# A change to a kernel

A Trainium2 kernel in raw Bass. Each change is traced through the code before it is run; then its result is given, and at the end why.

## The inputs

The reference program's inputs, by name, type and shape:

~~~text
x: float32 [4, 512, 512]
ctx_1024: float32 [4, 512, 256]
mask_BxS2_bf1: bool [4, 512]
L0_xattn_Wq: float32 [128, 256]
L0_xattn_bq: float32 [128]
L0_xattn_Wk: float32 [128, 256]
L0_xattn_bk: float32 [128]
L0_ffn_gate_w: float32 [8, 512]
L0_ffn_expert_fc1: float32 [8, 352, 512]
L0_ffn_expert_fc2: float32 [8, 352, 512]
L0_ffn_expert_proj: float32 [8, 512, 352]
L0_ffn_shared_fc1: float32 [1408, 512]
L0_ffn_shared_fc2: float32 [1408, 512]
L0_ffn_shared_proj: float32 [512, 1408]
L0_ffn_shared_gate_w: float32 [1, 512]
L1_xattn_Wq: float32 [512, 2048]
L1_xattn_Wk: float32 [256, 1024]
L1_xattn_Wv: float32 [256, 1024]
L1_xattn_Wo: float32 [2048, 512]
L1_ffn_SU_ug: float32 [512]
L1_ffn_SU_dp: float32 [2048]
L1_ffn_Wscale_ug: float32 [4096]
L1_ffn_Wscale_dp: float32 [512]
L1_ffn_W_up: float32 [2048, 512]
L1_ffn_W_gate: float32 [2048, 512]
L1_ffn_W_down: float32 [512, 2048]
~~~

## The kernel

This version passes the check below. Parts that the changes do not touch are left out, as marked.

~~~python
from contextlib import ExitStack
import numpy as np
import concourse.bass as bass
from concourse import mybir
F32 = mybir.dt.float32
F32R = mybir.dt.float32r
U8 = mybir.dt.uint8
I32 = mybir.dt.int32
ALU = mybir.AluOpType
ACT = mybir.ActivationFunctionType
AX = mybir.AxisListType
P = 128
B, S, C = 4, 512, 512
# ... lines 14 to 16 left out
TT = S // P
KC = C // P
KV = CV // P
D = 128
E, F_MOE, F_SHARED = 8, 352, 1408
RG = E + 2
# ... lines 23 to 36 left out
    def link(self, ins):
        ins.then_inc(self.sem, 1)
        self.n += 1
        self.eng.wait_ge(self.sem, self.n)
# ... lines 41 to 45 left out
def f32(ap):
    return ap.bitcast(F32)
def product(pe, out, lhs, rhs, start, stop):
    (lh, ll), (rh, rl) = lhs, rhs
    pe.matmul(out, lh, rh, start=start, stop=False)
    pe.matmul(out, lh, rl, start=False, stop=False)
    return pe.matmul(out, ll, rh, start=False, stop=stop)
def ln_buffers(sb, sem, xn):
    R = Bag()
    R.xTh, R.xTl = sb("xT_hi", [P, KC, TOK], F32R), sb("xT_lo", [P, KC, TOK], F32R)
    R.stats = sb("ln_stats", [P, NT, 6], F32)
    R.mv = sb("ln_mean_var", [P, NT, 2], F32)
    R.veps = sb("ln_var_eps", [P, NT], F32)
    R.rstd = sb("ln_rstd", [P, NT], F32)
    R.mhalf = sb("ln_minus_half", [P, TT], F32)
    R.xn = xn
    R.chain = sem("ln_chain")
    R.stats_done = sem("ln_stats_done")
    R.pool_chain = sem("ln_pool_chain")
    R.rstd_ready = sem("ln_rstd_ready")
    R.xn_ready = sem("ln_xn_ready")
    R.xn_turned = sem("ln_xn_turned")
    R.hi_ready = sem("ln_hi_ready")
    R.xT_ready = sem("ln_xT_ready")
    return R
def ln_gpsimd(pool, R, shift=None):
    ch = Chain(pool, R.pool_chain)
# ... lines 73 to 77 left out
        last = pool.tensor_tensor(R.rstd[:, t], R.veps[:, t], R.mhalf[:], ALU.pow)
# ... lines 79 to 84 left out
def ln_vector(dve, R, x, dst, bank, stored=None):
    ch = Chain(dve, R.chain)
# ... lines 87 to 100 left out
    def low(t):
        dve.wait_ge(R.hi_ready, t + 1)
        hi, lo = dst(t)
        dve.tensor_tensor(lo, bank(t)[:].rearrange("p (k n) -> p k n", k=KC), f32(hi),
                          ALU.subtract).then_inc(R.xT_ready, 1)
# ... lines 106 to 113 left out
def ln_scalar(act, R, dst, bank):
    def high(t):
        act.wait_ge(R.xn_turned, t + 1)
        act.activation(dst(t)[0], bank(t)[:].rearrange("p (k n) -> p k n", k=KC), ACT.Copy).then_inc(R.hi_ready, 1)
    return high
def program(nc, io):
# ... lines 120 to 125 left out
    with ExitStack() as top:
        x = top.enter_context(nc.sbuf_tensor("x", [P, NT, C], F32))
        ident = top.enter_context(nc.sbuf_tensor("ident", [P, P], F32))
        G = Bag()
        G.x, G.ident, G.ident_t = x, ident[:], ident
# ... lines 131 to 144 left out
def scope(nc, ctx, name):
    def sb(n, shape, dt):
        return ctx.enter_context(nc.sbuf_tensor(f"{name}_{n}", shape, dt))
    def ps(n, cols=512):
        return ctx.enter_context(nc.psum_tensor(f"{name}_{n}", [P, cols], F32))
    def sem(n):
        return ctx.enter_context(nc.semaphore(f"{name}_{n}"))
# ... lines 152 to 154 left out
def channel_attention(nc, io, G):
    WD_LAG = 2
    with ExitStack() as ctx:
        sb, ps, sem = scope(nc, ctx, "ca")
        first_sem = sem("first")
        R = ln_buffers(sb, sem, xn=[sb(f"xn{i}", [P, C], F32) for i in range(2)])
        x, ident = G.x, G.ident
# ... lines 162 to 164 left out
        Ah, Al = ([sb(f"attnT_{n}{i}", [P, TT, S], F32R) for i in range(2)] for n in ("hi", "lo"))
# ... lines 166 to 169 left out
        prob = [sb(f"prob{i}", [P, S], F32) for i in range(NPROB)]
# ... lines 171 to 188 left out
        M = Bag()
        M.ident_loaded = sem("ident_loaded")
        M.small_loaded = sem("small_loaded")
        M.const_loaded = sem("const_loaded")
        M.w_hi = sem("w_hi")
        M.w_ready = sem("w_ready")
        M.ctx_hi = sem("ctx_hi")
        M.ctx_ready = sem("ctx_ready")
        M.had_ready = sem("had_ready")
        M.qk_done = sem("qk_done")
        M.qk_hi = sem("qk_hi")
        M.qk_ready = sem("qk_ready")
        M.s_done = sem("s_done")
        M.max_ready = sem("max_ready")
        M.exp_done = sem("exp_done")
        M.norm_ready = sem("norm_ready")
        M.a_turned = sem("a_turned")
        M.a_hi = sem("a_hi")
        M.a_ready = sem("a_ready")
        M.x_done = sem("x_done")
        M.x_added = sem("x_added")
        M.chain = sem("chain")
        M.wd_scaled = sem("wd_scaled")
        M.wd_hi = sem("wd_hi")
        M.wd_ready = sem("wd_ready")
        M.wd_done = sem("wd_done")
        M.wd_out = sem("wd_out")
# ... lines 216 to 218 left out
        with nc.Block() as block:
            @block.sync
            def _(sp):
# ... lines 222 to 228 left out
                sp.dma_start(G.ident_t[:], io["ident"]).then_inc(M.ident_loaded, 16)
# ... lines 230 to 249 left out
            def _(pool):
                rstd = ln_gpsimd(pool, R)
                def ctx_low(b):
# ... lines 253 to 255 left out
                    pool.tensor_tensor(ctxl[b % 2][:], ctxr[b % 2][:], f32(ctxh[b % 2][:]),
                                       ALU.subtract).then_inc(M.ctx_ready, 1)
# ... lines 258 to 260 left out
                def wd_low(n):
# ... lines 262 to 264 left out
                    pool.tensor_tensor(wdl[n % 2][:], wds[n % 2][:], f32(wdh[n % 2][:]),
                                       ALU.subtract).then_inc(M.wd_ready, 1)
# ... lines 267 to 282 left out
            def _(act):
                high = ln_scalar(act, R, xT_tile(R), lambda t: psT)
                def ctx_high(b):
# ... lines 286 to 288 left out
                    act.activation(ctxh[b % 2][:], ctxr[b % 2][:], ACT.Copy).then_inc(M.ctx_hi, 1)
# ... lines 290 to 302 left out
                def attn_high(i):
# ... lines 304 to 307 left out
                    act.activation(Ah[b % 2][:, :, tt * P:(tt + 1) * P], columns(psA), ACT.Copy).then_inc(M.a_hi, 1)
                def wd_high(n):
# ... lines 310 to 312 left out
                    act.activation(wdh[n % 2][:], wds[n % 2][:], ACT.Copy).then_inc(M.wd_hi, 1)
                def wd_out(n):
# ... lines 315 to 317 left out
                    act.activation(wdz[n % 2][:], psW[:], ACT.Copy).then_inc(M.wd_out, 1)
                act.wait_ge(M.small_loaded, 32)
                act.activation(wh[:], wr[:], ACT.Copy).then_inc(M.w_hi, 1)
# ... lines 321 to 325 left out
                for i in range(NF + WD_LAG):
# ... lines 327 to 337 left out
                    if i == 0:
                        act.wait_ge(M.const_loaded, 32)
                        act.activation(hadr[:], had[:], ACT.Copy).then_inc(M.had_ready, 1)
# ... lines 341 to 345 left out
            def _(dve):
                ch = Chain(dve, M.chain)
                stats, norm, low = ln_vector(dve, R, x, xT_tile(R), lambda t: psT)
                def qk_low(b):
                    for j in range(2):
                        dve.wait_ge(M.qk_hi, 2 * b + j + 1)
                        dve.scalar_tensor_tensor(out=qkl[b % 2][:, j, :], in0=psQ[j][:], scalar=bias[:, j:j + 1],
                                                 in1=f32(qkh[b % 2][:, j, :]), op0=ALU.add,
                                                 op1=ALU.subtract).then_inc(M.qk_ready, 1)
                def row_max(i):
                    dve.wait_ge(M.s_done, i + 1)
                    ch.link(dve.reduce_max(mx[:, i:i + 1], psS[i % 2][:], axis=AX.X))
                    dve.tensor_scalar(nmx[:, i:i + 1], mx[:, i:i + 1], -1.0, None, ALU.mult).then_inc(M.max_ready, 1)
                def normalise(i):
                    dve.wait_ge(M.exp_done, i + 1)
                    ch.link(dve.reciprocal(inv[:, i:i + 1], tot[:, i:i + 1]))
                    dve.tensor_scalar(prob[i % NPROB][:], prob[i % NPROB][:], inv[:, i:i + 1], None,
                                      ALU.mult).then_inc(M.norm_ready, 1)
                def attn_low(i):
                    b, tt = divmod(i, TT)
                    m = slice(tt * P, (tt + 1) * P)
                    dve.wait_ge(M.a_hi, i + 1)
                    dve.tensor_tensor(Al[b % 2][:, :, m], columns(psA), f32(Ah[b % 2][:, :, m]),
                                      ALU.subtract).then_inc(M.a_ready, 1)
# ... lines 370 to 373 left out
                def add_x(t):
                    dve.wait_ge(M.x_done, t + 1)
                    dve.tensor_tensor(x[:, t, :], psX[:], x[:, t, :], ALU.add).then_inc(M.x_added, 1)
                dve.wait_ge(M.w_hi, 1)
                dve.tensor_tensor(wl[:], wr[:], f32(wh[:]), ALU.subtract).then_inc(M.w_ready, 1)
                dve.wait_ge(M.ctx_hi, 1)
                dve.tensor_tensor(ctxl[0][:], ctxr[0][:], f32(ctxh[0][:]), ALU.subtract).then_inc(M.ctx_ready, 1)
# ... lines 381 to 408 left out
            def _(pe):
                turn_x = ln_tensor(pe, R, ident, lambda t: psT)
                def qk(b):
# ... lines 412 to 414 left out
                    for j in range(2):
                        for k in range(KV):
                            last = product(pe, psQ[j][:], (wh[:, j, k, :], wl[:, j, k, :]),
                                           (ctxh[b % 2][:, k, :], ctxl[b % 2][:, k, :]), k == 0, k == KV - 1)
                        last.then_inc(M.qk_done, 1)
                def scores(i):
# ... lines 421 to 424 left out
                    m = slice(mt * P, (mt + 1) * P)
                    hi, lo = qkh[b % 2], qkl[b % 2]
                    product(pe, psS[i % 2][:], (hi[:, 0, m], lo[:, 0, m]), (hi[:, 1, :], lo[:, 1, :]),
                            True, True).then_inc(M.s_done, 1)
                def turn(i):
# ... lines 430 to 432 left out
                    for k in range(TT):
                        last = pe.transpose(psA[:, k * P:(k + 1) * P], prob[i % NPROB][:, k * P:(k + 1) * P], ident)
# ... lines 435 to 442 left out
                def weighted(t):
# ... lines 444 to 449 left out
                    tok = slice(t * P, (t + 1) * P)
                    for k in range(KC):
                        last = product(pe, psX[:], (R.xTh[:, k, tok], R.xTl[:, k, tok]),
                                       (Ah[b % 2][:, k, :], Al[b % 2][:, k, :]), k == 0, k == KC - 1)
# ... lines 454 to 474 left out
def gated_ffn(nc, io, G, name, weights, down, NG, GC, LAST):
    moe = name == "moe"
    XN = 4 if moe else 2
    STEPS = B * GC
    COUNT_STEP = 7
    LINKS = 2
    with ExitStack() as ctx:
        sb, ps, sem = scope(nc, ctx, name)
        x, ident = G.x, G.ident
        raw = [sb(f"w_raw{j}", [P, WSLICE], F32) for j in range(GC)]
        whi = [sb(f"w_hi{j}", [P, WSLICE], F32R) for j in range(GC)]
        wlo = [sb(f"w_lo{j}", [P, WSLICE], F32R) for j in range(GC)]
        act_out = [sb(f"silu{i}", [P, S], F32) for i in range(2)]
        hhi = [sb(f"hidden_hi{i}", [P, S], F32R) for i in range(2)]
        hlo = [sb(f"hidden_lo{i}", [P, S], F32R) for i in range(2)]
        psG = [ps(f"ps_gate{i}") for i in range(2)]
        psU = [ps(f"ps_up{i}") for i in range(2)]
        psY = [ps(f"ps_y{i}") for i in range(TT)]
        xn = [sb(f"xn{i}", [P, C], F32) for i in range(XN)]
        R = ln_buffers(sb, sem, xn=xn)
        PAIRS, EARLY = NT // 2, 2
        M = Bag()
        M.w_hi = sem("w_hi")
        M.w_ready = sem("w_ready")
        M.gate_done = sem("gate_done")
        M.up_done = sem("up_done")
        M.silu_done = sem("silu_done")
        M.hidden_steps = sem("hidden_steps")
        M.hidden_ready = sem("hidden_ready")
        M.hidden_free = sem("hidden_free")
        M.y_added = sem("y_added")
        M.const_loaded = sem("const_loaded")
        M.stored = sem("stored")
        M.prep = sem("prep")
        M.prep_pool = sem("prep_pool")
        M.prep_pe = sem("prep_pe")
        M.prep_act = sem("prep_act")
        M.normed = sem("normed")
        M.flown = sem("flown")
        M.rot_done = sem("rot_done")
        M.rot_hi = sem("rot_hi")
        M.rot_ready = sem("rot_ready")
        M.fold_loaded = sem("fold_loaded")
        M.fold_stored = sem("fold_stored")
        M.now_ready = sem("now_ready")
        raw_loaded = [sem(f"raw_loaded{j}") for j in range(GC)]
# ... lines 521 to 527 stand in the diff
            tiles = consts[:, E * E + E:]
            sums = sb("sums", [P, 2, P], F32)
            sums_r = sb("sums_r", [P, 2, P], F32R)
            lg = sb("logits", [P, NT, RG], F32)
# ... lines 532 to 537 left out
            first = [sb(f"is_entry{k}", [P, NT, E], F32) for k in range(2)]
# ... lines 539 to 566 left out
        else:
# ... lines 568 to 574 left out
            now = sb("scales_now", [P, 2, GC], F32)
            uTh, uTl = sb("uT_hi", [P, KC, S], F32R), sb("uT_lo", [P, KC, S], F32R)
# ... lines 577 to 580 left out
        def ln_bank(t):
            if t < 2 * EARLY:
                return psY[t]
            return (psG, psU)[t % 2][0 if t // 2 == EARLY else 1]
        rot_bank = (psG[0], psU[0])
        def pair_columns(n):
            return slice(n * 2 * P, (n + 1) * 2 * P)
# ... lines 588 to 593 left out
        def groups(eng, body):
            body(0, GC, "first")
            if NG == 3:
                body(1, GC, "middle")
            else:
                with eng.Fori(1, NG - 1) as g:
                    body(g, GC, "middle")
            body(NG - 1, LAST, "last")
        with nc.Block() as block:
            @block.sync
            def _(sp):
                if moe:
                    sp.dma_start(gr[:], io["router"]).then_inc(M.const_loaded, 16)
# ... lines 607 to 612 left out
                def load_chunk(g, j):
                    if down is None:
                        sp.dma_start(raw[j][:], weights[g * GC + j]).then_inc(raw_loaded[j], 16)
                    else:
                        sp.dma_start(raw[j][:, 0:2 * C], weights[g * GC + j]).then_inc(raw_loaded[j], 16)
                        sp.dma_start(raw[j][:, 2 * C:], down[g * GC + j]).then_inc(raw_loaded[j], 16)
                for j in range(GC):
# ... lines 620 to 626 left out
                def refill(g, gc):
                    for j in range(gc):
                        sp.wait_ge(M.w_ready, ((g - 1) * GC + j + 1) * 3)
                        load_chunk(g, j)
                if NG == 3:
                    refill(1, GC)
                else:
                    with sp.Fori(1, NG - 1) as g:
                        refill(g, GC)
# ... lines 636 to 647 left out
            def _(pool):
# ... lines 649 to 651 left out
                if moe:
                    ch = Chain(pool, M.prep_pool)
                    had_v, fold_v = (d.rearrange("n p c -> p n c") for d in (G.had_dram, G.fold_dram))
                    for k in range(C // FOLD):
                        c = slice(k * FOLD, (k + 1) * FOLD)
# ... lines 657 to 660 left out
                        for st in range(4):
                            src = fold[st % 2][:].rearrange("p (a two b) c -> p a two (b c)", two=2, b=1 << st)
                            dst = fold[1 - st % 2][:].rearrange("p (a two b) c -> p a two (b c)", two=2, b=1 << st)
                            pool.tensor_tensor(dst[:, :, 0, :], src[:, :, 0, :], src[:, :, 1, :], ALU.add).then_inc(M.prep_pool, 1)
                            ch.n += 1
                            ch.link(pool.tensor_tensor(dst[:, :, 1, :], src[:, :, 0, :], src[:, :, 1, :], ALU.subtract))
                        pool.dma_start(fold_v[:, :, c], fold[0][:]).then_inc(M.fold_stored, 16)
                    pool.wait_ge(M.fold_stored, 16 * (C // FOLD))
                    ch.link(pool.memset(slots[:], 0))
# ... lines 670 to 688 left out
            def _(act):
                def split_hi(g, j):
                    act.wait_ge(raw_loaded[j], 16 * raw_parts * (g + 1))
                    for part in range(3):
                        c = slice(part * C, (part + 1) * C)
                        act.activation(whi[j][:, c], raw[j][:, c], ACT.Copy).then_inc(M.w_hi, 1)
                high = ln_scalar(act, R, ln_dst, ln_bank)
                def rot_high(n):
                    for half in range(2):
                        act.wait_ge(M.rot_done, 2 * n + half + 1)
                        act.activation(R.xTh[:, 2 * half:2 * half + 2, pair_columns(n)],
                                       rot_bank[half][:].rearrange("p (m n) -> p m n", m=2), ACT.Copy).then_inc(M.rot_hi, 1)
                def high_pair(n):
                    if not moe and n >= 2:
                        act.wait_ge(M.rot_done, 2 * (n - 1))
                    high(2 * n)
# ... lines 705 to 711 stand in the diff
                def norm_pair(n):
                    for t in (2 * n, 2 * n + 1):
                        if t % TT == 0:
                            act.wait_ge(R.rstd_ready, t // TT + 1)
# ... lines 716 to 728 left out
                    rot_high(1)
                split_hi(0, 1)
                if not moe:
# ... lines 732 to 740 stand in the diff
                        high_pair(turned_at(s))
                    if rotated_at(s) is not None:
                        rot_high(rotated_at(s))
# ... lines 744 to 750 stand in the diff
                        if s < gc - (GC - 2):
                            act.wait_ge(M.hidden_free, g * STEPS + s + 1)
                            split_hi(g, GC - 2 + s)
                        if b == B - 1 and j >= 2 and which != "last":
                            act.wait_ge(M.hidden_free, g * STEPS + s + 1)
                            split_hi(g + 1, j - 2)
                        act.wait_ge(M.gate_done, g * STEPS + s + 1)
                        act.wait_ge(M.hidden_ready, g * STEPS + s + 1)
                        if not moe and s == 0:
                            act.wait_ge(M.now_ready, g + 1)
# ... lines 761 to 769 stand in the diff
            def _(dve):
                def split_lo(g, j):
                    for part in range(3):
                        c = slice(part * C, (part + 1) * C)
                        dve.wait_ge(M.w_hi, (g * GC + j) * 3 + part + 1)
                        last = dve.tensor_tensor(wlo[j][:, c], raw[j][:, c], f32(whi[j][:, c]), ALU.subtract)
# ... lines 776 to 781 left out
                def scale_and_fly(t):
# ... lines 783 to 785 left out
                    def butterfly(dst, src, view):
                        src, dst = (v[:].rearrange(view, two=2, n=P) for v in (src, dst))
                        dve.tensor_tensor(dst[:, :, 0, :], src[:, :, 0, :], src[:, :, 1, :], ALU.add).then_inc(M.flown, 1)
                        fly.n += 1
                        return dve.tensor_tensor(dst[:, :, 1, :], src[:, :, 0, :], src[:, :, 1, :], ALU.subtract)
# ... lines 791 to 793 left out
                def rot_low(n):
                    for half in range(2):
                        dve.wait_ge(M.rot_hi, 2 * n + half + 1)
                        rows = (slice(None), slice(2 * half, 2 * half + 2), pair_columns(n))
                        dve.tensor_tensor(R.xTl[rows], rot_bank[half][:].rearrange("p (m n) -> p m n", m=2),
                                          f32(R.xTh[rows]), ALU.subtract).then_inc(M.rot_ready, 1)
                for t in range(TT):
                    stats(t)
# ... lines 802 to 812 stand in the diff
                        t = slice(4 * q, 4 * q + 4)
                        own = pr[:, t, :].unsqueeze(3).broadcast_to([P, 4, E, E])
                        other = pr[:, t, :].unsqueeze(2).broadcast_to([P, 4, E, E])
                        rt.link(dve.tensor_tensor(beats[:], other, own, ALU.is_gt))
                        rt.link(dve.tensor_tensor(ties[:], other, own, ALU.is_equal))
                        rt.link(dve.tensor_tensor(ties[:], ties[:], lower.unsqueeze(1).broadcast_to([P, 4, E, E]), ALU.mult))
                        rt.link(dve.tensor_tensor(beats[:], beats[:], ties[:], ALU.add))
                        rt.link(dve.reduce_sum(rank[:, t, :], beats[:], axis=AX.X))
                    def choose():
                        for k in range(2):
                            rt.link(dve.tensor_scalar(first[k][:], rank[:], float(k), None, ALU.is_equal))
                            rt.link(dve.tensor_tensor(scr[:], pr[:], first[k][:], ALU.mult))
                            rt.link(dve.reduce_sum(weight[k][:], scr[:], axis=AX.X))
                        dve.tensor_tensor(chosen[:], first[0][:], first[1][:], ALU.add).then_inc(M.routed, 1)
                    def count():
                        dve.wait_ge(M.counted, 1)
                        dve.tensor_copy(slot[:], psG[1][:, 0:NT * E].rearrange("p (t e) -> p t e", t=NT)).then_inc(M.routed, 1)
                        dve.tensor_copy(load[:], psU[1][:, 0:E]).then_inc(M.routed, 1)
                        dve.wait_ge(M.routed, 3)
                    def place_tiles():
# ... lines 833 to 837 left out
                        rt.link(dve.tensor_tensor(end[:], start[:], ntile[:], ALU.add))
# ... lines 839 to 843 left out
                        rt.link(dve.tensor_tensor(slot[:], slot[:], start[:].unsqueeze(1).broadcast_to([P, NT, E]), ALU.add))
                    def place_entries(k):
                        rt.link(dve.tensor_tensor(scr[:], slot[:], first[k][:], ALU.mult))
                        rt.link(dve.reduce_sum(posf[k][:], scr[:], axis=AX.X))
                        rt.link(dve.tensor_copy(pos[k][:], posf[k][:]))
                        rt.link(dve.tensor_scalar(low7[:], pos[k][:], P - 1, None, ALU.bitwise_and))
                        rt.link(dve.tensor_scalar(high[:], pos[k][:], P.bit_length() - 1, None, ALU.logical_shift_right))
                        rt.link(dve.tensor_copy(entries[k][:].bitcast(F32)[:, :, 1], weight[k][:]))
                        rt.link(dve.tensor_scalar(posf[k][:], low7[:], float(TILES * SUBS), None, ALU.mult))
# ... lines 853 to 859 stand in the diff
                            rank_experts(s - 2)
                        if s == 6:
                            choose()
                        if s == COUNT_STEP:
# ... lines 864 to 867 left out
                else:
                    dve.wait_ge(M.const_loaded, 48)
                    up_s, gate_s = scales[:, 0, :], scales[:, 1, :]
                    ch.link(dve.tensor_tensor(up_s, tabs[:, 0, :], tabs[:, 2, :], ALU.mult))
                    ch.link(dve.tensor_scalar(up_s, up_s, float((C * INTER) ** -0.5), None, ALU.mult))
                    ch.link(dve.tensor_scalar(gate_s, tabs[:, 1, :], float(C ** -0.5), None, ALU.mult))
                    dve.tensor_copy(now[:], scales[:, :, 0:GC]).then_inc(M.now_ready, 1)
# ... lines 875 to 901 left out
                def body(g, gc, which):
                    def add_x(b):
                        dve.wait_ge(M.hidden_free, g * STEPS + (b + 1) * gc + 2)
                        for lt in range(TT):
# ... lines 906 to 912 stand in the diff
                                ins = dve.tensor_tensor(x[:, t, :], psY[lt][:], x[:, t, :], ALU.add)
                            ins.then_inc(M.y_added, 1)
                    for s in range(B * gc):
                        b, j = divmod(s, gc)
                        if s < gc - (GC - 2):
                            split_lo(g, GC - 2 + s)
# ... lines 919 to 925 left out
                        if moe:
                            ins = dve.tensor_tensor(hid[:], psU[s % 2][:], act_out[s % 2][:], ALU.mult)
                        else:
                            ins = dve.scalar_tensor_tensor(out=hid[:], in0=psU[s % 2][:], scalar=now[:, 0, j:j + 1],
# ... lines 930 to 935 left out
                        dve.tensor_tensor(hlo[s % 2][:], hid[:], f32(hhi[s % 2][:]), ALU.subtract).then_inc(M.hidden_ready, 1)
                        if j == 0 and b >= 1:
                            add_x(b - 1)
                        if which == "first":
# ... lines 940 to 942 left out
                    if not moe and which != "last":
                        dve.tensor_copy(now[:], scales[:, :, bass.ds((g + 1) * GC, GC)]).then_inc(M.now_ready, 1)
# ... lines 945 to 947 left out
            def _(pe):
                turn_x = ln_tensor(pe, R, ident, ln_bank)
                def rotate(n):
                    pe.wait_ge(R.xT_ready, 2 * n + 2)
                    pe.wait_ge(M.prep_act, 1)
                    if n >= 1:
                        pe.wait_ge(M.rot_ready, 2 * n)
                    c = slice(n % 2 * 2 * P, (n % 2 + 1) * 2 * P)
                    for k in range(KC):
                        rows = rot_bank[k // 2][:, k % 2 * 2 * P:(k % 2 + 1) * 2 * P]
                        pe.matmul(rows, hadr[:], uTh[:, k, c], start=True, stop=False)
                        last = pe.matmul(rows, hadr[:], uTl[:, k, c], start=False, stop=True)
                        if k % 2:
# ... lines 961 to 971 stand in the diff
                        pe.wait_ge(M.routed, 1)
                        pe.wait_ge(M.hidden_steps, (at + 2) * LINKS + 1)
                        for d in range(NT):
                            pe.matmul(psG[1][:, d * E:NT * E], sums_r[:, min(d, 1), :],
                                      chosen[:, 0:NT - d, :].rearrange("p t e -> p (t e)"), start=d == 0, stop=d == NT - 1)
                        for t in range(NT):
                            last = pe.matmul(psU[1][:, 0:E], sums_r[:, 1, :], chosen[:, t, :], start=t == 0, stop=t == NT - 1)
# ... lines 979 to 985 left out
                def gate_up(g, gc, s, which):
                    b, j = divmod(s % (B * gc), gc)
                    at = g * STEPS + s
                    if which == "first":
                        if j == 0 and s < STEPS:
                            pe.wait_ge(R.xT_ready if moe else M.rot_ready, TT * (b + 1))
                        if s >= 2:
                            if turned_at(s - 2) is not None:
                                pe.wait_ge(R.xT_ready, 2 * turned_at(s - 2) + 2)
# ... lines 995 to 1001 stand in the diff
                        for k in range(KC):
                            c = slice(o + k * P, o + (k + 1) * P)
                            tok = slice(b * S, (b + 1) * S)
# ... lines 1005 to 1011 stand in the diff
                    if j == 0:
                        pe.wait_ge(M.y_added, (g * B + b) * TT + 1)
                    for lt in range(TT):
# ... lines 1015 to 1020 stand in the diff
                    if turned_at(s) is not None:
                        turn_x(2 * turned_at(s))
                        turn_x(2 * turned_at(s) + 1)
                    if rotated_at(s) is not None and s > 0:
                        rotate(rotated_at(s))
                    if moe and s % GC == 2:
                        logits(s // GC)
                def body(g, gc, which):
                    for s in range(B * gc):
                        if moe and which == "middle" and s == COUNT_STEP + 1:
                            pe.wait_ge(M.routed, 3)
                        if not (which == "last" and s == B * gc - 1):
                            gate_up(g, gc, s + 1, which)
                        if which == "first":
# ... lines 1035 to 1041 stand in the diff
                groups(pe, body)
def sparse_experts(nc, io, G):
    GATE, UP, DOWN = 0, KC * F_MOE, 2 * KC * F_MOE
    widths = [min(P, F_MOE - f * P) for f in range(FCH)]
    with ExitStack() as ctx:
        sb, ps, sem = scope(nc, ctx, "ex")
        ident = G.ident
# ... lines 1049 to 1052 left out
        xh = [sb(f"xT_hi{i}", [P, KC, SLOTS], F32R) for i in range(2)]
        xl = [sb(f"xT_lo{i}", [P, KC, SLOTS], F32R) for i in range(2)]
# ... lines 1055 to 1059 left out
        mask8 = sb("mask", [P, B * S], U8)
# ... lines 1061 to 1063 left out
        M = Bag()
# ... lines 1065 to 1069 left out
        M.weight_now = sem("weight_now")
        M.mask_loaded = sem("mask_loaded")
        M.gu_hi = sem("gate_up_hi")
        M.gu_ready = sem("gate_up_ready")
        M.down_hi = sem("down_hi")
        M.down_ready = sem("down_ready")
        M.turned = sem("turned")
        M.x_hi = sem("x_hi")
        M.x_ready = sem("x_ready")
        M.h_done = sem("h_done")
        M.silu_done = sem("silu_done")
        M.prod_done = sem("prod_done")
        M.hidden_hi = sem("hidden_hi")
        M.hidden_ready = sem("hidden_ready")
        M.y_done = sem("y_done")
        M.y_copied = sem("y_copied")
        def steps(eng, body):
            body(0, 0, "first")
# ... lines 1088 to 1094 left out
        with nc.Block() as block:
# ... lines 1096 to 1114 left out
            def _(pool):
                def add_rows(j):
                    for u in range(SUBS):
# ... lines 1118 to 1121 left out
                        pool.indirect_dma_start(
                            out=G.x_dram, out_offset=bass.IndirectOffsetOnAxis(ap=G.slot_token[:, n:n + 1], axis=0),
                            in_=ysb[u][:], in_offset=None, compute_op=ALU.add).then_inc(y_summed[u], 16)
# ... lines 1125 to 1139 left out
            def _(act):
                def split_gate_up(j, p):
                    act.wait_ge(gu_loaded[p], (j + 2 - p) * 8)
                    for a, b in ((GATE, UP), (UP, DOWN)):
                        act.activation(whi[p][:, a:b], raw[p][:, a:b], ACT.Copy).then_inc(M.gu_hi, 1)
                def split_down(j, p):
                    act.wait_ge(down_loaded[p], (j + 2 - p) * 8)
                    act.activation(whi[p][:, DOWN:], raw[p][:, DOWN:], ACT.Copy).then_inc(M.down_hi, 1)
                def turned_high(j, p):
                    for u in range(SUBS):
                        act.wait_ge(M.turned, SUBS * j + u + 1)
                        act.activation(xh[p][:, :, u * P:(u + 1) * P], psT[u][:].rearrange("p (k n) -> p k n", k=KC),
                                       ACT.Copy).then_inc(M.x_hi, 1)
                def weigh_y(j, p):
                    act.wait_ge(M.weight_now, j + 1)
                    for u in range(SUBS):
# ... lines 1156 to 1158 left out
                        act.activation(ysb[u][:], psY[u][:], ACT.Copy, scale=wnow[p][:, u:u + 1]).then_inc(M.y_copied, 1)
# ... lines 1160 to 1163 left out
                def body(j, p, which):
# ... lines 1165 to 1168 left out
                    for f, w in enumerate(widths):
                        act.wait_ge(M.h_done, FCH * j + f + 1)
                        if which != "first":
# ... lines 1172 to 1175 left out
                    if which != "first":
# ... lines 1177 to 1182 left out
            def _(dve):
                def split_gate_up(j, p):
                    for n, (a, b) in enumerate(((GATE, UP), (UP, DOWN))):
                        dve.wait_ge(M.gu_hi, 2 * j + n + 1)
                        dve.tensor_tensor(wlo[p][:, a:b], raw[p][:, a:b], f32(whi[p][:, a:b]), ALU.subtract).then_inc(M.gu_ready, 1)
                def split_down(j, p):
                    dve.wait_ge(M.down_hi, j + 1)
                    dve.tensor_tensor(wlo[p][:, DOWN:], raw[p][:, DOWN:], f32(whi[p][:, DOWN:]), ALU.subtract).then_inc(M.down_ready, 1)
                def turned_low(j, p):
                    for u in range(SUBS):
                        dve.wait_ge(M.x_hi, SUBS * j + u + 1)
                        dve.tensor_tensor(xl[p][:, :, u * P:(u + 1) * P], psT[u][:].rearrange("p (k n) -> p k n", k=KC),
                                          f32(xh[p][:, :, u * P:(u + 1) * P]), ALU.subtract).then_inc(M.x_ready, 1)
# ... lines 1196 to 1198 left out
                def body(j, p, which):
# ... lines 1200 to 1204 left out
                    for f, w in enumerate(widths):
                        dve.wait_ge(M.silu_done, FCH * j + f + 1)
                        if which != "first":
# ... lines 1208 to 1211 left out
                    for f, w in enumerate(widths):
                        dve.wait_ge(M.prod_done, FCH * j + f + 1)
                        if which != "first":
# ... lines 1215 to 1217 left out
                        dve.tensor_tensor(hl[f][0:w, :], prod[f][0:w, :], f32(hh[f][0:w, :]), ALU.subtract).then_inc(M.hidden_ready, 1)
# ... lines 1219 to 1222 left out
                dve.tensor_scalar(G.mask_bias[:], mask8[:], MASKED, -MASKED, ALU.mult, ALU.add)
                dve.reduce_max(G.any_key[:], mask8[:].rearrange("p (b s) -> p b s", b=B), axis=AX.X)
            @block.tensor
            def _(pe):
                def turn(j, p):
# ... lines 1228 to 1230 left out
                    for u in range(SUBS):
                        for k in range(KC):
                            last = pe.transpose(psT[u][:, k * P:(k + 1) * P], rows[p][u][:, k * P:(k + 1) * P], ident)
                        last.then_inc(M.turned, 1)
                def down(j, p):
# ... lines 1236 to 1238 left out
                    for u in range(SUBS):
                        m = slice(u * P, (u + 1) * P)
                        for f, w in enumerate(widths):
                            c = slice(DOWN + f * C, DOWN + (f + 1) * C)
                            ins = product(pe, psY[u][:], (hh[f][0:w, m], hl[f][0:w, m]),
# ... lines 1244 to 1246 left out
                def body(j, p, which):
                    pe.wait_ge(M.gu_ready, 2 * (j + 1))
                    pe.wait_ge(M.x_ready, SUBS * (j + 1))
                    if which != "first":
                        pe.wait_ge(M.prod_done, FCH * j)
                    for f, w in enumerate(widths):
                        for o, half in ((GATE, 0), (UP, SLOTS)):
                            for k in range(KC):
                                c = slice(o + k * F_MOE + f * P, o + k * F_MOE + f * P + w)
                                ins = product(pe, psH[f][0:w, half:half + SLOTS], (whi[p][:, c], wlo[p][:, c]),
                                              (xh[p][:, k, :], xl[p][:, k, :]), k == 0, k == KC - 1)
# ... lines 1258 to 1260 left out
                    if which != "first":
# ... lines 1262 to 1264 left out
def cross_attention(nc, io, G):
# ... lines 1266 to 1271 left out
    with ExitStack() as ctx:
        sb, ps, sem = scope(nc, ctx, "xa")
        x, ident = G.x, G.ident
        ctxr = [sb(f"ctx{i}", [P, KV, S], F32) for i in range(2)]
        ctxh, ctxl = sb("ctx_hi", [P, KV, S], F32R), sb("ctx_lo", [P, KV, S], F32R)
        NQ, NKV, NO = KC * HPG * D, 2 * KV * D, HPG * C
# ... lines 1278 to 1282 left out
        qh, ql = ([sb(f"q_{n}{i}", [P, S], F32R) for i in range(2)] for n in ("hi", "lo"))
        kh, kl = ([sb(f"k_{n}{i}", [P, S], F32R) for i in range(2)] for n in ("hi", "lo"))
        vh, vl = sb("v_hi", [P, S], F32R), sb("v_lo", [P, S], F32R)
        o_hi = [sb(f"out_hi{i}", [P, S], F32R) for i in range(3)]
        o_lo = [sb(f"out_lo{i}", [P, S], F32R) for i in range(3)]
        prob = [sb(f"prob{i}", [P, S], F32) for i in range(4)]
        PTh, PTl = sb("probT_hi", [P, TT, S], F32R), sb("probT_lo", [P, TT, S], F32R)
# ... lines 1290 to 1297 left out
        R = ln_buffers(sb, sem, xn=prob[2:])
        x_loaded = [sem(f"x_loaded{b}") for b in range(B)]
        vT = sb("vT", [P, S], F32)
        shift = sb("ln_shift", [P, NT], F32)
        M = Bag()
        ctx_loaded = [sem(f"ctx_loaded{i}") for i in range(2)]
        M.qkv_loaded = sem("qkv_loaded")
        M.o_loaded = sem("o_loaded")
        M.qk_hi = sem("qk_hi")
        M.qk_ready = sem("qk_ready")
        M.wv_hi = sem("wv_hi")
        M.wv_ready = sem("wv_ready")
        M.wo_hi = sem("wo_hi")
        M.wo_ready = sem("wo_ready")
        M.ctx_hi = sem("ctx_hi")
        M.ctx_ready = sem("ctx_ready")
        M.proj_done = sem("proj_done")
        M.proj_hi = sem("proj_hi")
        M.proj_ready = sem("proj_ready")
        M.s_done = sem("s_done")
        M.max_ready = sem("max_ready")
        M.exp_done = sem("exp_done")
        M.norm_ready = sem("norm_ready")
        M.p_turned = sem("p_turned")
        M.pt_hi = sem("pt_hi")
        M.pt_ready = sem("pt_ready")
        M.o_done = sem("o_done")
        M.x_added = sem("x_added")
        M.chain = sem("chain")
        M.v_turned = sem("v_turned")
        M.v_hi = sem("v_hi")
        M.v_ready = sem("v_ready")
# ... lines 1330 to 1347 left out
        def groups(eng, body):
            body(0, "first")
# ... lines 1350 to 1356 left out
        with nc.Block() as block:
            @block.sync
            def _(sp):
                def load_x(b):
                    rows = G.x_dram[b * S:(b + 1) * S, :].rearrange("(t p) c -> p t c", p=P)
# ... lines 1362 to 1386 left out
            def _(pool):
                rstd = ln_gpsimd(pool, R, shift)
                def ctx_low(pair, b):
                    pool.wait_ge(M.ctx_hi, pair + 1)
                    pool.tensor_tensor(ctxl[:], ctxr[b % 2][:], f32(ctxh[:]), ALU.subtract).then_inc(M.ctx_ready, 1)
# ... lines 1392 to 1400 left out
            def _(act):
                def split_qk(g):
                    act.wait_ge(M.qkv_loaded, 16 * (g + 1))
                    act.activation(qkvh[:, 0:NQK], rqkv[:, 0:NQK], ACT.Copy).then_inc(M.qk_hi, 1)
                def split_v(g):
                    act.activation(qkvh[:, NQK:], rqkv[:, NQK:], ACT.Copy).then_inc(M.wv_hi, 1)
                def split_o(g):
                    act.wait_ge(M.o_loaded, 16 * (g + 1))
                    act.activation(woh[:], ro, ACT.Copy).then_inc(M.wo_hi, 1)
                def proj_high(at, out):
                    act.wait_ge(M.proj_done, at.n + 1)
                    act.activation(out[:], psP[at.bank][:], ACT.Copy).then_inc(M.proj_hi, 1)
# ... lines 1413 to 1416 left out
                def turned_high(i, tt):
                    act.wait_ge(M.p_turned, i + 1)
                    act.activation(PTh[:, :, tt * P:(tt + 1) * P], psT[tt % 2][:].rearrange("p (k n) -> p k n", k=TT),
                                   ACT.Copy).then_inc(M.pt_hi, 1)
                act.wait_ge(ctx_loaded[0], 16)
                act.activation(ctxh[:], ctxr[0][:], ACT.Copy).then_inc(M.ctx_hi, 1)
# ... lines 1423 to 1441 left out
                def body(g, which):
                    for ul, b, h, pair, u, i, left in units(g, which):
# ... lines 1444 to 1456 left out
                        if h == 0:
                            proj_high(this_v(pair), vT)
                            if left >= 2:
                                act.wait_ge(ctx_loaded[(b + 1) % 2], 16 * (g * (B // 2) + (b + 1) // 2 + 1))
                                act.activation(ctxh[:], ctxr[(b + 1) % 2][:], ACT.Copy).then_inc(M.ctx_hi, 1)
# ... lines 1462 to 1464 left out
                        if h == 0:
                            act.wait_ge(M.v_turned, pair + 1)
                            act.activation(vh[:], psO[1][:], ACT.Copy).then_inc(M.v_hi, 1)
# ... lines 1468 to 1483 left out
            def _(dve):
                def split_qk(g):
                    dve.wait_ge(M.qk_hi, g + 1)
                    dve.tensor_tensor(qkvl[:, 0:NQK], rqkv[:, 0:NQK], f32(qkvh[:, 0:NQK]), ALU.subtract).then_inc(M.qk_ready, 1)
                def split_v(g):
                    dve.wait_ge(M.wv_hi, g + 1)
                    dve.tensor_tensor(qkvl[:, NQK:], rqkv[:, NQK:], f32(qkvh[:, NQK:]), ALU.subtract).then_inc(M.wv_ready, 1)
                def split_o(g):
                    dve.wait_ge(M.wo_hi, g + 1)
                    dve.tensor_tensor(wol[:], ro, f32(woh[:]), ALU.subtract).then_inc(M.wo_ready, 1)
                def proj_low(at, hi, lo):
                    dve.wait_ge(M.proj_hi, at.n + 1)
                    dve.tensor_tensor(lo[:], psP[at.bank][:], f32(hi[:]), ALU.subtract).then_inc(M.proj_ready, 1)
# ... lines 1497 to 1512 left out
                def turned_low(i, tt):
                    dve.wait_ge(M.pt_hi, i + 1)
                    dve.tensor_tensor(PTl[:, :, tt * P:(tt + 1) * P], psT[tt % 2][:].rearrange("p (k n) -> p k n", k=TT),
                                      f32(PTh[:, :, tt * P:(tt + 1) * P]), ALU.subtract).then_inc(M.pt_ready, 1)
                def add_x(pair, b, tt):
                    dve.wait_ge(M.o_done, pair * TT + tt + 1)
                    t = TT * b + tt
                    dve.tensor_tensor(x[:, t, :], psO[tt % 2][:], x[:, t, :], ALU.add).then_inc(M.x_added, 1)
# ... lines 1521 to 1542 left out
                def body(g, which):
                    for ul, b, h, pair, u, i, left in units(g, which):
# ... lines 1545 to 1569 left out
                        if h == 0:
                            dve.wait_ge(M.v_hi, pair + 1)
                            dve.tensor_tensor(vl[:], psO[1][:], f32(vh[:]), ALU.subtract).then_inc(M.v_ready, 1)
# ... lines 1573 to 1593 left out
            def _(pe):
# ... lines 1595 to 1602 left out
                def query(at, b, h, ks):
                    for k in ks:
                        tok = slice(b * S, (b + 1) * S)
# ... lines 1606 to 1623 left out
                def scores(i, tt, q, k):
                    at_least(pe, M.max_ready, i - 1)
                    m = slice(tt * P, (tt + 1) * P)
                    product(pe, psS[tt % 2][:], (qh[q][:, m], ql[q][:, m]), (kh[k][:], kl[k][:]), True, True).then_inc(M.s_done, 1)
# ... lines 1628 to 1778 left out
~~~

## The check

Each version is built for the chip and then run in the instruction-level simulator with its race detector on. The run must end, and the outputs must be finite and agree with the reference within bounds. A version can fail by a data race, a semaphore race, a deadlock, NaN or inf, wrong values, a read of memory that it has not written, or a refusal by the build. The simulator fills memory that was never written with NaN and refuses most reads of bytes that still belong to an earlier tile.

## Change 1, to the kernel above

~~~diff
--- before.py
+++ after.py
@@ -521,7 +521,10 @@
         raw_parts = 1 if down is None else 2
         if moe:
             gr = sb("router", [P, KC, RG], F32)
-            grh, grl = sb("router_hi", [P, KC, RG], F32R), sb("router_lo", [P, KC, RG], F32R)
+            grs = sb("router_hi_lo", [P, KC, 2 * RG], F32R)
+            grh, grl = grs[:, :, 0:RG], grs[:, :, RG:]
+            lgT = sb("logitsT", [2 * RG, S], F32)
+            fold2 = sb("sum_of_parts", [2 * RG, RG], F32)
             consts = sb("route_consts", [P, E * E + E + TILES], F32)
             lower = consts[:, 0:E * E].rearrange("p (a b) -> p a b", a=E)
             fills = consts[:, E * E:E * E + E]
@@ -705,7 +708,7 @@
                     high(2 * n + 1)
                 act.wait_ge(M.const_loaded, 48)
                 if moe:
-                    act.activation(grh[:], gr[:], ACT.Copy).then_inc(M.prep_act, 1)
+                    act.activation(grh, gr[:], ACT.Copy).then_inc(M.prep_act, 1)
                     act.activation(sums_r[:], sums[:], ACT.Copy).then_inc(M.prep_act, 1)
                 else:
                     act.activation(hadr[:], had[:], ACT.Copy).then_inc(M.prep_act, 1)
@@ -732,9 +735,9 @@
                     norm_pair(2)
                 def gates(b):
                     t = slice(TT * b, TT * b + TT)
-                    act.wait_ge(M.prep_pe, b + 1)
-                    act.activation(lg[:, t, :], psG[0][:, 0:TT * RG].rearrange("p (t e) -> p t e", t=TT), ACT.Copy).then_inc(M.prep_act, 1)
-                    act.wait_ge(M.prep_act, 3 + 2 * b)
+                    act.wait_ge(M.prep_pe, 2 * b + 2)
+                    act.activation(lg[:, t, :], psU[0][:, 0:TT * RG].rearrange("p (t e) -> p t e", t=TT), ACT.Copy).then_inc(M.prep_act, 1)
+                    act.wait_ge(M.prep_act, 4 + 3 * b)
                     act.activation(sig[:, t], lg[:, t, E], ACT.Sigmoid).then_inc(M.prep_act, 1)
                 def beside(s):
                     if turned_at(s) is not None:
@@ -744,7 +747,8 @@
                     if not moe and turned_at(s + 1) is not None:
                         norm_pair(turned_at(s + 1))
                     if moe and s % GC == 2:
-                        gates(s // GC)
+                        act.wait_ge(M.prep_pe, 2 * (s // GC) + 1)
+                        act.activation(lgT[:], psG[0][0:2 * RG, :], ACT.Copy).then_inc(M.prep_act, 1)
                 def body(g, gc, which):
                     for s in range(B * gc):
                         b, j = divmod(s, gc)
@@ -761,9 +765,11 @@
                         ins = act.activation(act_out[s % 2][:], psG[s % 2][:], ACT.Silu, scale=1.0 if moe else now[:, 1, j:j + 1])
                         ins.then_inc(M.silu_done, 1)
                         if which == "first":
+                            if moe and s % GC == 3:
+                                gates(s // GC)
                             beside(s)
                         if moe and which == "middle" and s == 1:
-                            act.wait_ge(M.prep, 3)
+                            act.wait_ge(M.prep, 4)
                             act.activation(pr[:], pr[:], ACT.Exp).then_inc(M.prep_act, 1)
                 groups(act, body)
             @block.vector
@@ -802,11 +808,12 @@
                 ch = Chain(dve, M.prep)
                 if moe:
                     dve.wait_ge(M.prep_act, 1)
-                    ch.link(dve.tensor_tensor(grl[:], gr[:], f32(grh[:]), ALU.subtract))
+                    ch.link(dve.tensor_tensor(grl, gr[:], f32(grh), ALU.subtract))
+                    ch.link(dve.tensor_tensor(fold2[:], ident[0:2 * RG, 0:RG], ident[0:2 * RG, RG:2 * RG], ALU.add))
                     rt = Chain(dve, M.route_chain)
                     def rank_experts(q):
                         if q == 0:
-                            dve.wait_ge(M.prep_act, 3 + 2 * B)
+                            dve.wait_ge(M.prep_act, 3 + 3 * B)
                             rt.link(dve.reduce_sum(sc1[:], pr[:], axis=AX.X))
                             rt.link(dve.reciprocal(sc1[:], sc1[:]))
                             rt.link(dve.tensor_tensor(pr[:], pr[:], sc1[:].unsqueeze(2).broadcast_to([P, NT, E]), ALU.mult))
@@ -853,7 +860,7 @@
                         dve.tensor_tensor(place[k][:], posf[k][:], high[:], ALU.add).then_inc(M.places_ready, 1)
                     def route(s):
                         if s == 0:
-                            dve.wait_ge(M.prep_act, 2 + 2 * B)
+                            dve.wait_ge(M.prep_act, 2 + 3 * B)
                             ch.link(dve.reduce_max(sc1[:], lg[:, :, 0:E], axis=AX.X))
                             ch.link(dve.tensor_tensor(pr[:], lg[:, :, 0:E], sc1[:].unsqueeze(2).broadcast_to([P, NT, E]), ALU.subtract))
                         if 2 <= s < 6:
@@ -906,7 +913,7 @@
                             t = TT * b + lt
                             if moe:
                                 if lt == 0:
-                                    dve.wait_ge(M.prep_act, 4 + 2 * b)
+                                    dve.wait_ge(M.prep_act, 5 + 3 * b)
                                 ins = dve.scalar_tensor_tensor(out=x[:, t, :], in0=psY[lt][:], scalar=sig[:, t:t + 1],
                                                                in1=x[:, t, :], op0=ALU.mult, op1=ALU.add)
                             else:
@@ -961,11 +968,16 @@
                             last.then_inc(M.rot_done, 1)
                 def logits(b):
                     pe.wait_ge(M.prep, 1)
+                    tok = slice(b * S, (b + 1) * S)
+                    for k in range(KC):
+                        pe.matmul(psG[0][0:2 * RG, :], grs[:, k, :], R.xTh[:, k, tok], start=k == 0, stop=False)
+                        last = pe.matmul(psG[0][0:2 * RG, :], grs[:, k, :], R.xTl[:, k, tok], start=False, stop=k == KC - 1)
+                    last.then_inc(M.prep_pe, 1)
+                def turn_logits(b):
+                    pe.wait_ge(M.prep, 2)
+                    pe.wait_ge(M.prep_act, 3 + 3 * b)
                     for t in range(TT):
-                        for k in range(KC):
-                            tok = slice((TT * b + t) * P, (TT * b + t + 1) * P)
-                            last = product(pe, psG[0][:, t * RG:(t + 1) * RG], (R.xTh[:, k, tok], R.xTl[:, k, tok]),
-                                           (grh[:, k, :], grl[:, k, :]), k == 0, k == KC - 1)
+                        last = pe.matmul(psU[0][:, t * RG:(t + 1) * RG], lgT[:, t * P:(t + 1) * P], fold2[:], start=True, stop=True)
                     last.then_inc(M.prep_pe, 1)
                 if moe:
                     def count_entries(at):
@@ -995,7 +1007,7 @@
                             if rotated_at(s - 2) is not None:
                                 pe.wait_ge(M.rot_ready, 2 * rotated_at(s - 2) + 2)
                             if moe and (s - 2) % GC == 2:
-                                pe.wait_ge(M.prep_act, 3 + 2 * ((s - 2) // GC))
+                                pe.wait_ge(M.prep_act, 4 + 3 * ((s - 2) // GC))
                     pe.wait_ge(M.w_ready, (g * GC + s // (B * gc) * gc + j + 1) * 3)
                     pe.wait_ge(M.hidden_steps, at * LINKS + 1)
                     for bank, o, done in ((psG, 0, M.gate_done), (psU, C, M.up_done)):
@@ -1005,7 +1017,7 @@
                             last = product(pe, bank[s % 2][:], (whi[j][:, c], wlo[j][:, c]),
                                            (R.xTh[:, k, tok], R.xTl[:, k, tok]), k == 0, k == KC - 1)
                         last.then_inc(done, 1)
-                def down_step(g, gc, s):
+                def down_step(g, gc, s, which):
                     b, j = divmod(s, gc)
                     at = g * STEPS + s
                     pe.wait_ge(M.hidden_ready, at + 3)
@@ -1015,6 +1027,8 @@
                         m = slice(lt * P, (lt + 1) * P)
                         last = product(pe, psY[lt][:], (hhi[s % 2][:, m], hlo[s % 2][:, m]),
                                        (whi[j][:, 2 * C:], wlo[j][:, 2 * C:]), j == 0, j == gc - 1)
+                        if moe and which == "first" and s % GC == 2 and lt == TT // 2 - 1:
+                            turn_logits(s // GC)
                     last.then_inc(M.hidden_free, 1)
                 def beside(s):
                     pe.wait_ge(M.hidden_steps, (s + 2) * LINKS + 1)
@@ -1035,7 +1049,7 @@
                             beside(s)
                         if moe and which == "middle" and s == COUNT_STEP:
                             count_entries(g * STEPS + s)
-                        down_step(g, gc, s)
+                        down_step(g, gc, s, which)
                         if which == "first" and s == 0 and not moe:
                             rotate(rotated_at(s))
                 gate_up(0, GC, 0, "first")
~~~

### Trace

1. The diff, hunk by hunk.
- Allocation: `grs` [P, KC, 20] F32R replaces two tiles, with views `grh` and `grl`; new `lgT` [20, 512] F32 and `fold2` [20, 10] F32.
- ACT prep: writes the view `grh`.
- `gates(b)`: reads `psU[0]` instead of `psG[0]`, waiting `prep_pe` 2b+2 and `prep_act` 4+3b.
- ACT `beside`: copies `psG[0][0:20, :]` to `lgT` and increments `prep_act`.
- ACT `body`: runs `gates` at s%GC==3; the exp waits `prep` 4.
- DVE: `fold2` is one more `prep` link; `prep_act` thresholds become 3+3B, 2+3B and 5+3b.
- PE: `logits` is turned round into `psG[0]`; `turn_logits` writes `psU[0]` columns 0:40.
- `gate_up` waits `prep_act` 4+3b. `down_step` takes `which` and calls `turn_logits` after lt = 1.

2. Shapes of the new matmuls. Stationary `grs[:, k, :]` is [128, 20] and moving `R.xTh[:, k, tok]` is [128, 512], so the output is [20, 512]: 2048 bytes, one bank. In `turn_logits`, `lgT[:, t*P:(t+1)*P]` is [20, 128] and `fold2[:]` is [20, 10], giving [128, 10] at columns 10t. Both operands there are F32. Four tiles fill columns 0:40, exactly what `psU[0][:, 0:TT * RG]` reads.

3. Does the arithmetic give the same logits? Rows 0:10 hold hi·(xh+xl), rows 10:20 hold lo·(xh+xl). `fold2` adds identity columns 0:10 and 10:20 over rows 0:20, so row r feeds column r mod 10. The sum is the old three products plus lo·lo, a tiny term.

4. Could one bad router column now poison the others, since every row is contracted against zeros? The load is `sp.dma_start(gr[:], io["router"])`, which covers all ten columns, so nothing unwritten enters. The values of the padding column are decided off the printed lines; no NaN source shows there.

5. Who writes each new buffer? `grh` comes from ACT (`prep_act` 1). `grl` comes from DVE after `dve.wait_ge(M.prep_act, 1)`, link `prep` = 1. `logits` waits `prep` 1, so both halves of `grs` exist. `fold2` is `prep` = 2 and `turn_logits` waits 2. `ident` was loaded in the first stage and both its slices start at partition 0, so the two DVE inputs share a quadrant. All 20 partitions of `lgT` are written by the ACT copy, which PSUM access permits to ScalarE.

6. Values of `prep`: 1 `grl`, 2 `fold2`, then in `route(0)` reduce_max 3 and subtract 4. ACT's exp waits 4, hence after `pr` is complete.

7. Values of `prep_act`: 1 and 2 are prep. Then `lgT` is 3+3b, `lg` 4+3b, `sig` 5+3b. For b=0: 3, 4, 5. For b=1: 6, 7, 8. For b=3: 12, 13, 14. `route(0)` waits 2+12 = 14, the last sigmoid. Exp makes 15, and `rank_experts(0)` waits 3+12 = 15. `add_x(b)` waits 5+3b, its own sigmoid. All increments come from ACT's FIFO queue.

8. Values of `prep_pe`: `logits(b)` makes 2b+1 and `turn_logits(b)` makes 2b+2. The ACT waits match. The printed increments are all from PE, whose matmuls complete in program order.

9. Is `psG[0]` free at `logits(0)`, s = 2? `beside(2)` first waits `hidden_steps` 4·LINKS+1 = 9. `gate_up(at)` waits at·2+1 before reusing the bank of step at−2, so the value 2s+5 is step s's first link: 9 is step 2's product, issued after its silu. Both `psG[0]` and `psU[0]` have then been read. `gate_up(3)`, already issued, uses bank index 1.

10. Is `psU[0]` free at `turn_logits(0)`? The same wait covers it, and `down_step(2)` additionally waits `hidden_ready` 5. Could a LayerNorm transpose own `psU[0]`? `ln_bank` gives index 0 only to tiles 4 and 5. `turned_at` is left out, but for it `gate_up` waits `xT_ready` before using the same parity again, and each later s%4==2 comes after such a `gate_up`. Only a pair 2 turned at s=2 itself would meet it; ACT's `beside` would then finish `high_pair` first, while the DVE low read is not printed there.

11. Who next overwrites bank 0? `gate_up(4)`, issued in trip s=3, waits `prep_act` 4+3·0 = 4. That value follows both ACT's `psG[0]` read (3) and its `psU[0]` read (4). For s=8 the wait is 7, for s=12 it is 10. For `gate_up(16)`, still called with "first" in trip 15, (16−2)%4 = 2 and the wait is 13, the copy for b=3. The moved read is guarded even at the group boundary.

12. Can the moved copy deadlock? PE order: `gate_up(3)`, `beside(2)` with `logits(0)`, `down_step(2)` with `turn_logits(0)`, then `gate_up(4)`. ACT order: silu(2), `lgT` copy, silu(3), `gates(0)`, `beside(3)`. `turn_logits(0)` needs `prep_act` 3, which needs only `logits(0)`. Silu(3) needs `gate_done` 4, from `gate_up(3)`. `gates(0)` needs `prep_pe` 2. `gate_up(4)` needs 4, and `gates(0)` stands before `beside(3)`, so ACT does not wait first on a turn that PE issues after `gate_up(4)`. Trip 14/15 repeats this; ACT's wait at s=15 is `hidden_free` 16, met by `down_step(13)` if two counts precede the loop, as `add_x`'s `+ 2` shows. No cycle.

13. Is `lgT` overwritten while PE reads it? The copy for b=1 waits `prep_pe` 3, which lies after `turn_logits(0)` = 2 on PE.

14. Does the interleaving damage an accumulation? `turn_logits` touches `psU[0]`; the open groups are in the four `psY` banks. PSUM - Partial Sum Buffer in the Trainium skill says `first_mm` clears bits only in the written bank, not data, so the four `start=True` tiles in `psU[0]` keep earlier columns and none accumulates later. In `logits`, one start at k=0 and seven additions complete the group. The name `last` inside `turn_logits` is local; `hidden_free` still hangs on the lt=3 product.

15. Space grows by 2048+40 bytes per partition plus any padding. `raw`, `whi`, `wlo` (72 KiB), `xT` (64), `x` (32), hidden and silu (12) and `xn` (8) make 188 KiB of roughly 208; the fold, mask and route buffers are left out, so the total cannot be formed. This is the residual risk.

16. Weighing: every renumbered wait matches its increment, and no cycle appears. The riskiest new access is the PE write and ACT read of `psU[0]` beside the gate/up stream; it is closed by `pe.wait_ge(M.hidden_steps, (s + 2) * LINKS + 1)` before and `pe.wait_ge(M.prep_act, 4 + 3 * ((s - 2) // GC))` after. The forecast is a pass, with the unseen space total and hidden thresholds as the doubt.

Verdict before the run: it passes the check (chance of passing: 85 in 100).

### Result

The version passed the check.

## Why change 1 passed

A near version deadlocked:

~~~text
DeadlockException: Deadlock detected!
simulate(): machine quiescent with 22 timeline(s) still parked — deadlock:
  core 0 I-1493: parked on SemWait { wait: SyncWait { sync_type: semaphore, id: 149, ant_name: Some("moe_ln_xn_ready"), wait_mode: sem_ge_imm, wait_value: Some(11), wait_reg: None }, receive_overhead_ns: 0 }
  core 0 I-1574: parked on SemWait { wait: SyncWait { sync_type: semaphore, id: 146, ant_name: Some("moe_ln_stats_done"), wait_mode: sem_ge_imm, wait_value: Some(16), wait_reg: None }, receive_overhead_ns: 35 }
[cut]
~~~

From that version to this one:

~~~diff
--- before.py
+++ after.py
@@ -750,6 +750,4 @@
                         act.wait_ge(M.prep_pe, 2 * (s // GC) + 1)
                         act.activation(lgT[:], psG[0][0:2 * RG, :], ACT.Copy).then_inc(M.prep_act, 1)
-                    if moe and s % GC == 3:
-                        gates(s // GC)
                 def body(g, gc, which):
                     for s in range(B * gc):
@@ -768,4 +766,6 @@
                         ins.then_inc(M.silu_done, 1)
                         if which == "first":
+                            if moe and s % GC == 3:
+                                gates(s // GC)
                             beside(s)
                         if moe and which == "middle" and s == 1:
~~~

The easiest break was the place of `gates(s // GC)` in ACT's program. Its copy of `lg` makes `prep_act` 4+3b, and PE's `gate_up` waits for exactly that value: `pe.wait_ge(M.prep_act, 4 + 3 * ((s - 2) // GC))`. In trip s with s%GC==3, PE issues `gate_up(s + 1)` before its own `beside(s)`, which holds `turn_x`. ACT's `beside(s)` can contain `high_pair(turned_at(s))`, which waits `xn_turned` from that same `turn_x`.

Here `gates` stands in `body` before `beside(s)`, so ACT raises `prep_act` first and PE moves on to the turn. It needs only `turn_logits`, issued in the previous trip's `down_step`.

In the near version `gates` was the last item of ACT's `beside`. Where such a trip turns a pair, ACT waits for the turn, the turn stands behind `gate_up`, and `gate_up` waits for `gates`. This rule is read from the code's queue order.

The message fits a stopped LayerNorm pipeline: `moe_ln_xn_ready` 11 and `moe_ln_stats_done` 16 never come. It is cut and does not show the `prep_act` or `xn_turned` waits. `turned_at` is left out too, so the exact trip is only likely.

On a chip. No chip run of this version is shown, and a pass in the simulator leaves that open.

The trace in hindsight. The forecast was right. Step 12 decided it: "`gates(0)` stands before `beside(3)`, so ACT does not wait first on a turn that PE issues after `gate_up(4)`", which is the one order in which the near version differs. Steps 7, 8 and 11 supply its counts; recounted, the waits for `gate_up` 4, 8, 12 and 16 are 4, 7, 10 and 13. Step 10 rested on the left-out `turned_at`, step 12 on two early `hidden_free` counts, and step 15 on buffers left out. The result settles the space doubt and, for this simulated run, the bank and threshold doubts.

To carry over. When a producer moves to another engine's later trip, walk both queues through that trip and check that the increment the other engine awaits is issued before any wait on work queued behind that engine's wait.
